# A change to a kernel

A Trainium2 kernel in raw Bass for eight cores. Each change is traced through the code before it is run; then its result is given, and at the end why.

## The inputs

From the reference program:

~~~python
kernel_name = 'mk_adaln_attn_ffn_d1_seqx_r4_9855e8'
~~~

The reference program's inputs, by name, type and shape, before any split over the cores:

~~~text
x: float32 [2, 1024, 256]
cond_1024: float32 [2, 256]
L0_cond_Wx: float32 [256, 1024]
L0_cond_Wh: float32 [256, 1024]
L0_cond_b: float32 [1024]
L0_attn_norm_w: float32 [256]
L0_attn_W_in: float32 [256, 1024]
L0_attn_conv_w: float32 [512, 1, 4]
L0_attn_conv_b: float32 [512]
L0_attn_W_x: float32 [512, 33]
L0_attn_w_dt: float32 [512]
L0_attn_b_dt: float32 [512]
L0_attn_A_log: float32 [512, 16]
L0_attn_D_param: float32 [512]
L0_attn_W_out: float32 [512, 256]
L0_cond2_w_q: float32 [256, 256]
L0_cond2_b_q: float32 [256]
L0_cond2_w_k: float32 [256, 256]
L0_cond2_b_k: float32 [256]
L0_cond2_w_v: float32 [256, 256]
L0_cond2_b_v: float32 [256]
L0_cond2_w_o: float32 [256, 256]
L0_cond2_b_o: float32 [256]
L0_cond2_w_f1: float32 [256, 1024]
L0_cond2_b_f1: float32 [1024]
L0_cond2_w_f2: float32 [1024, 256]
L0_cond2_b_f2: float32 [256]
L0_cond2_w_ada: float32 [256, 1536]
L0_cond2_b_ada: float32 [1536]
L0_ffn_w1_w: float32 [1024, 256]
L0_ffn_w1_s: float32 [1024]
L0_ffn_w2_w: float32 [1024, 256]
L0_ffn_w2_s: float32 [1024]
L0_ffn_h1_w: float32 [1024, 1024]
L0_ffn_h1_s: float32 [1024]
L0_ffn_h2_w: float32 [1024, 1024]
L0_ffn_h2_s: float32 [1024]
L0_ffn_w3_w: float32 [256, 1024]
L0_ffn_w3_s: float32 [256]
~~~

## The kernel

This version passes the check below. Parts that the changes do not touch are left out, as marked.

~~~python
import math
from contextlib import ExitStack
import numpy as np
import concourse.bass as bass
from concourse import mybir
F32 = mybir.dt.float32
F16 = mybir.dt.float16
BF16 = mybir.dt.bfloat16
I32 = mybir.dt.int32
U16 = mybir.dt.uint16
ALU = mybir.AluOpType
ACT = mybir.ActivationFunctionType
AX = mybir.AxisListType
P = 128
CORES = 8
B, T, D = 2, 1024, 256
PARTS = CORES // B
OWN = T // PARTS
KD = D // P
NT = T // P
OT = OWN // P
BANK = 512
# ... lines 23 to 30 left out
DI, DS, DCONV = 512, 16, 4
CI = DI // P
# ... lines 33 to 52 left out
    def sb(self, name, shape, dtype=F32, side="left"):
        return self.stack.enter_context(self.nc.sbuf_tensor(name, shape, dtype, side=side))
# ... lines 55 to 66 left out
def row(ap, width):
    return ap.unsqueeze(len(ap.shape)).broadcast_to(list(ap.shape) + [width])
# ... lines 69 to 71 left out
def lstm_inputs(nc, sems, A, xw, rest, low, wq, gate_scale, ident, ident_s, raw_copies, prepare, w_in, copies):
    with ExitStack() as stack:
# ... lines 74 to 95 left out
        scaled, split, rested, parted = s.sem("a_scaled"), s.sem("a_split"), s.sem("a_rested"), s.sem("a_parted")
# ... lines 97 to 102 left out
        with nc.Block() as block:
# ... lines 104 to 154 left out
            def _(act):
# ... lines 156 to 164 left out
                for k in range(KD):
                    nc.scalar.activation(w_in[:, k, :], w_in[:, k, :], ACT.Copy, scale=norm_w[:, k:k + 1]).then_inc(folded, 1)
                act.wait_ge(folded, KD)
            @block.vector
            def _(dve):
# ... lines 170 to 205 left out
                V.tensor_copy(wq[:, 0, :, :], ws[:, :, :]).then_inc(split, 1)
                dve.wait_ge(split, 1)
                V.tensor_tensor(wq[:, 1, :, :], ws[:, :, :], wq[:, 0, :, :], ALU.subtract).then_inc(split, 1)
                for n in range(1, len(PAIRS)):
                    part(n)
                dve.wait_ge(split, 2)
                dve.wait_ge(parted, len(PAIRS))
def lstm(nc, sems, A, xw, rest, low, wq, gate_scale, ident_s, hist, a_neg, differs, adaT):
    GS = SEG // 2
    HALF = 2.0 ** (HEXP - 1)
    with ExitStack() as stack:
# ... lines 217 to 247 left out
        S = [{n: recurrence.new(f"l_{n}{g}") for n in names.split()} for g in range(2)]
# ... lines 249 to 253 left out
        def run(block, first, again):
# ... lines 255 to 295 left out
            def _(act):
                act.preload_act_table_set("exp_and_others")
                if not again:
# ... lines 299 to 301 left out
                    nc.scalar.activation(a_neg[:, :, :], a_neg[:, :, :], ACT.Copy, scale=-1.0).then_inc(made, 1)
                    act.wait_ge(made, 2)
                for n, (i, j, g) in enumerate(halves):
# ... lines 305 to 321 left out
                    nc.scalar.activation(og1[:, :, seg], og[:, :, seg], ACT.Copy, scale=HALF, bias=HALF).then_inc(X["og1"], 1)
# ... lines 323 to 393 left out
        def keep(act, i, j, g, first_run):
# ... lines 395 to 397 left out
            if j >= 0:
                nc.scalar.activation(hist[:, :, seg, j], hf[:, :, seg], ACT.Copy, scale=2.0 ** -HEXP).then_inc(X["kept"], 1)
            elif j == -1:
                nc.scalar.activation(start_h[:, :, seg], hf[:, :, seg], ACT.Copy).then_inc(X["kept"], 1)
                nc.scalar.activation(start_c[:, :, seg], gates[:, 1 - i % 2, 3, :, seg], ACT.Copy).then_inc(X["kept"], 1)
# ... lines 403 to 465 left out
def prepare_mamba(pool, nc, ident, raw, made, step):
# ... lines 467 to 471 left out
    nc.gpsimd.tensor_copy(w_bc[:, :, 1, :], w_x[:, :, 0:1].broadcast_to([P, CI, 2 * DS])).then_inc(step, 1)
    nc.gpsimd.tensor_copy(sel[:, :, :], row(sel32[:, :], P)).then_inc(step, 1)
    pool.wait_ge(step, 1)
    nc.gpsimd.tensor_tensor(conv_h[:, :, 0:DCONV], conv_w[:, :, :], half[:, 0:1].unsqueeze(2).broadcast_to([P, CI, DCONV]),
                            ALU.mult).then_inc(step, 1)
    nc.gpsimd.tensor_tensor(conv_h[:, :, DCONV], conv_b[:, :], half[:, 0:1].broadcast_to([P, CI]),
                            ALU.mult).then_inc(step, 1)
    pool.wait_ge(step, 8)
    for c in range(CI):
        for tap in range(DCONV):
            nc.gpsimd.tensor_tensor(conv_d[:, c, tap, :], ident[:, :], conv_h[:, c, tap:tap + 1].broadcast_to([P, P]),
                                    ALU.mult).then_inc(step, 1)
        nc.gpsimd.tensor_tensor(par_d[:, c, :], ident[:, :], d_par[:, c:c + 1].broadcast_to([P, P]),
                                ALU.mult).then_inc(step, 1)
    pool.wait_ge(step, 8 + CI * (DCONV + 1))
def mamba(nc, sems, hist, x1, ident, W):
    L = BANK
    NCH = T // L
    assert NCH == 2
# ... lines 491 to 499 stand in the diff
    BC, DTB = (33, 31), (38, 38)
    SPLIT = ((41, 43, 45, 47, 49), (37, 38, 39, 40, 41))
    V = ((47, 48, 49, 50), (43, 44, 44, 47))
    ABS = ((49, 50, 51, 52), (48, 48, 51, 52))
    EXP = ((51, 52, 53, 54), (52, 55, 56, 56))
    LN = ((55, 56, 57, 58), (57, 59, 60, 60))
    DT = ((55, 56, 57, 58), (58, 60, 61, 62))
    U = ((57, 58, 59, 60), (59, 61, 62, 63))
    ZP = (28, 35, 40, 45)
    ZTH, Z2 = ((36, 36, 40, 40), (35, 40, 44, 51)), ((38, 39, 42, 43), (36, 41, 46, 52))
    FIRST_XP = {9: (0, 1), 10: (2,), 11: (3,)}
# ... lines 511 to 514 left out
    with ExitStack() as stack:
        s = Scope(nc, stack, sems)
        rstd = s.sb("rstd", [P, L])
        xn = s.sb("xn", [P, KD, L])
        xp = s.sb("xp", [P, CI, DCONV - 1 + T])
        cv = s.sb("cv", [P, 2, L])
        sq = cv
        th = s.sb("th", [P, 2, L])
        xc = s.sb("xc", [P, CI, L])
        parts = s.sb("bc_parts", [P, 2, L], BF16)
        rest = s.sb("bc_rest", [P, L])
        dt = s.sb("dt", [P, 2, CI, L])
# ... lines 527 to 532 stand in the diff
        state = s.sb("state", [P, DS, CI])
        mean = s.sb("mean_m", [P, P])
# ... lines 535 to 541 stand in the diff
        def fbank(j, c):
            return ps_a[:, 0, :] if j == 0 and c % 2 == 0 else ps_f[:, :]
        def bc_bank(j):
            return ps_f[:, :] if j else ps_r[:, :]
        def z_source(j, c):
            return zbank(j, c) if j else z2[:, j, c, :]
        def zbank(j, c):
            return ps_f[:, :] if j else ps_y[:, c, :]
        def last_bank(i):
            return (ps_f[:, 0:D], ps_r[:, 0:D], ps_a[:, 0, 0:D], ps_a[:, 1, 0:D])[i]
        def at(slots, t):
            return [c for c, slot in enumerate(slots) if slot == t]
        def on_pe(j, c):
            return sum(CI - e for e in EARLY[:j]) + c + 1 - EARLY[j]
        with nc.Block() as block:
            @block.sync
            def _(sp):
                sems.clear_last(sp)
            @block.tensor
            def _(pe):
                def project_in(c, bank, src):
                    for k in range(KD):
# ... lines 564 to 570 stand in the diff
                        for k in range(KD):
                            last = nc.tensor.matmul(ps_f[:, :], mean[:, :], sq[:, k, :], start=k == 0, stop=k == KD - 1)
                        last.then_inc(S["ms"], 1)
                    if t in XPROJ and j:
                        c = XPROJ.index(t)
                        pe.wait_ge(S["xn"], (j + 1) * KD)
                        if c == 0:
                            pe.wait_ge(S["rstd"], j + 1)
                        else:
                            pe.wait_ge(S["xp"], j * CI + c)
                        project_in(c, ps_f[:, :], xn)
                    for half in range(2):
                        if t - 2 * half in CONV[j][EARLY[j]:]:
                            c = CONV[j].index(t - 2 * half)
                            if half == 0:
                                pe.wait_ge(S["xp"], j * CI + (CI if c else CI - 1))
                                if c - (1 if j else 2) >= EARLY[j]:
                                    pe.wait_ge(S["cth"], j * CI + c - (0 if j else 1))
                            for tap in (2 * half, 2 * half + 1):
                                last = nc.tensor.matmul(fbank(j, c), conv_d[:, c, tap, :],
                                                        xp[:, c, j * L + tap:j * L + tap + L],
                                                        start=tap == 0, stop=tap == DCONV - 1)
                            if half:
                                last.then_inc(S["conv"], 1)
                    if t in (BC[j], BC[j] + 2):
                        if j and t == BC[j]:
                            pe.wait_ge(S["cth"], (j + 1) * CI)
                        for c in (t - BC[j], t - BC[j] + 1):
                            pe.wait_ge(S["xc"], j * CI + c + 1)
                            last = nc.tensor.matmul(bc_bank(j), w_bc[:, c, :, :].rearrange("p r n -> p (r n)"), xc[:, c, :],
                                                    start=c == 0, stop=c == CI - 1)
                        if t > BC[j]:
                            last.then_inc(S["bc"], 1)
                    if t == DTB[j]:
                        pe.wait_ge(S["split"], j * 5 + (3 if j else 1))
                        nc.tensor.matmul(ps_f[:, :], one[32:33, :], rest[32:33, :], start=True, stop=True).then_inc(S["dtp"], 1)
                def z(j, t):
                    if t in ZP:
                        c = ZP.index(t)
                        pe.wait_ge(S["xn"], (j + 1) * KD)
                        pe.wait_ge(S["xp"], (j + 1) * CI)
                        if c == 0 and j:
                            pe.wait_ge(S["x1"], j * TL)
                        elif j:
                            pe.wait_ge(S["z2"], j * CI + c)
                        for k in range(KD):
                            last = nc.tensor.matmul(zbank(j, c), w_in[:, k, DI + c * P:DI + (c + 1) * P], xn[:, k, :],
                                                    start=k == 0, stop=k == KD - 1)
                        last.then_inc(S["zp"], 1)
                def b_row(r):
                    pe.wait_ge(S["split"], (r // DS + 1) * 5)
                    if r:
                        pe.wait_ge(S["c_in"], r)
                    nc.tensor.matmul(ps_r[:, :], sel[:, r % DS, :], parts[:, r // DS, :], start=True,
# ... lines 625 to 630 stand in the diff
                    if j:
                        pe.wait_ge(S["yz"], CI * (j - 1) + c + 1)
                    else:
                        pe.wait_ge(S["z_in"], c + 1)
                    nc.tensor.matmul(ps_y[:, c, :], par_d[:, c, :], xc[:, c, :], start=True, stop=False,
                                     skip_group_check=True)
                def project(j, i):
                    bank = ps_f[:, 0:D]
                    if i == 0:
                        pe.wait_ge(S["z2"], CI * (j + 1))
                        pe.wait_ge(S["v"], CI * min(j + 2, NCH))
                    if j * TL + i:
                        pe.wait_ge(S["x1"], j * TL + i)
                    for k in range(KD):
                        nc.tensor.matmul(bank[:, k * P:(k + 1) * P], hs[j][:, k, i * P:(i + 1) * P], ident[:, :],
                                         start=k == 0, stop=False, skip_group_check=True)
                    for c in range(CI):
                        pe.wait_ge(S["yz"], j * CI + c + 1)
                        last = nc.tensor.matmul(bank, z2[:, j, c, i * P:(i + 1) * P], w_out[:, c, :],
                                                start=False, stop=c == CI - 1, skip_group_check=True)
                    last.then_inc(S["out"], 1)
                def project_last():
                    j = NCH - 1
                    pe.wait_ge(S["z2"], CI * NCH)
                    pe.wait_ge(S["x1"], j * TL)
                    pe.wait_ge(S["c_in"], ROWS)
                    pe.wait_ge(S["scan"], ROWS * CI)
                    for i in range(TL):
                        for k in range(KD):
                            nc.tensor.matmul(last_bank(i)[:, k * P:(k + 1) * P], hs[j][:, k, i * P:(i + 1) * P], ident[:, :],
                                             start=k == 0, stop=False, skip_group_check=True)
                    for c in range(CI):
                        pe.wait_ge(S["yz"], j * CI + c + 1)
                        for i in range(TL):
                            last = nc.tensor.matmul(last_bank(i), z2[:, j, c, i * P:(i + 1) * P], w_out[:, c, :],
# ... lines 666 to 686 stand in the diff
                        b_row(r + 1)
                    for c in range(CI):
                        if n == 0 and j:
                            skip(j, c)
                        if r == ROWS - 1 and c >= LAST_HC:
                            pe.wait_ge(S["hc_v"], c - LAST_HC + 1)
                        else:
                            pe.wait_ge(S["hc"], r * CI + c + 1)
                        nc.tensor.matmul(ps_y[:, c, :], ident[:, :], hc[:, c, :], start=False, stop=n == DS - 1,
                                         skip_group_check=True).then_inc(S["y"], 1)
                        if c == 1 and r + 1 < ROWS:
                            c_row(r + 1)
                        if j + 1 < NCH:
                            front(j + 1, n * CI + c)
                        if j:
                            if n * CI + c in PROJ:
                                project(j - 1, PROJ.index(n * CI + c))
                            z(j, n * CI + c)
                project_last()
            @block.scalar
            def _(act):
                def front(j, t):
                    if t == SQ:
# ... lines 710 to 722 stand in the diff
                        c = XP.index(t)
                        act.wait_ge(S["xproj"], j * CI + c + 1)
                        first = DCONV - 1 + j * L
                        nc.scalar.activation(xp[:, c, first:first + L], ps_f[:, :], ACT.Copy).then_inc(S["xp"], 1)
                    if t in CV[j]:
                        c = CV[j].index(t)
                        if c == 0:
                            act.preload_act_table_set("exp_and_others")
                            act.wait_ge(S["ms"], j + 1)
                        if c >= 2:
                            act.wait_ge(S["xc"], j * CI + c - 1)
                        half_b = conv_h[:, c, DCONV:DCONV + 1]
                        if c < EARLY[j]:
                            act.wait_ge(S["tap"], (sum(EARLY[:j]) + c + 1) * DCONV)
                            nc.scalar.activation(th[:, c % 2, :], cv[:, c, :], ACT.Tanh).then_inc(S["cth"], 1)
                        else:
                            act.wait_ge(S["conv"], on_pe(j, c))
                            nc.scalar.activation(cv[:, c % 2, :], fbank(j, c), ACT.Identity, bias=half_b).then_inc(S["cv"], 1)
                            nc.scalar.activation(th[:, c % 2, :], fbank(j, c), ACT.Tanh, bias=half_b).then_inc(S["cth"], 1)
                    for c in at(V[j], t):
                        act.wait_ge(S["dtp"], j + 1)
                        nc.scalar.activation(uu[:, j, c, :], ps_f[:, :], ACT.Identity, scale=w_dt[:, c:c + 1],
                                             bias=b_dt[:, c:c + 1]).then_inc(S["v"], 1)
                    for c in at(ABS[j], t) if j else ():
                        act.wait_ge(S["v"], j * CI + c + 1)
                        nc.scalar.activation(dt[:, j, c, :], uu[:, j, c, :], ACT.Abs).then_inc(S["abs"], 1)
                    for c in at(EXP[j], t):
                        act.wait_ge(S["abs"], j * CI + c + 1)
                        nc.scalar.activation(dt[:, j, c, :], dt[:, j, c, :], ACT.Exp, scale=-1.0).then_inc(S["exp"], 1)
                    for c in at(LN[j], t):
                        if c == 0 and j:
                            act.preload_act_table_set("natural_log_exp_and_others")
                        act.wait_ge(S["exp"], j * CI + c + 1)
                        nc.scalar.activation(dt[:, j, c, :], dt[:, j, c, :], ACT.Ln, bias=1.0).then_inc(S["soft"], 1)
                def z(j, t):
                    for c in at(ZTH[j], t):
                        if c == 0 and j:
                            act.preload_act_table_set("exp_and_others")
                        if j:
                            act.wait_ge(S["zp"], j * CI + c + 1)
                        else:
                            act.wait_ge(S["z_in"], c + 1)
                        if c < 2:
                            act.wait_ge(S["xc"], NCH * CI)
# ... lines 767 to 772 stand in the diff
                    act.wait_ge(S["c_row"], r + 1)
                    nc.scalar.activation(cb[:, r % 3, :], ps_r[:, :], ACT.Copy).then_inc(S["c_in"], 1)
                for t in range(SQ, SLOTS):
                    if t == V[0][0]:
                        front(1, SQ)
                        act.preload_act_table_set("natural_log_exp_and_others")
# ... lines 779 to 786 stand in the diff
                        i = r * CI + c
                        act.wait_ge(S["dt"], j * CI + c + 1)
                        if i >= 2:
# ... lines 790 to 797 stand in the diff
                        if c == 2 and 1 <= r <= DS * (NCH - 1):
                            act.wait_ge(S["scan"], r * CI)
                            nc.scalar.activation(state[:, (r - 1) % DS, :], hh[:, (r - 1) % 2, :, L - 1:L]
# ... lines 801 to 814 stand in the diff
                    if t in FIRST_XP and j == 0:
                        dve.wait_ge(S["rstd"], 1)
                        for c in FIRST_XP[t]:
# ... lines 818 to 829 stand in the diff
                            x = xp[:, c, j * L + tap:j * L + tap + L]
                            if tap == 0:
                                dve.wait_ge(S["xp"], j * CI + c + 1)
                                dve.wait_ge(S["ms"], j + 1)
                                nc.vector.tensor_scalar(cv[:, c, :], x, conv_h[:, c, 0:1], conv_h[:, c, DCONV:DCONV + 1],
                                                        ALU.mult, ALU.add).then_inc(S["tap"], 1)
                            else:
                                dve.wait_ge(S["tap"], (sum(EARLY[:j]) + c) * DCONV + tap)
                                nc.vector.scalar_tensor_tensor(cv[:, c, :], x, conv_h[:, c, tap:tap + 1], cv[:, c, :],
                                                               ALU.mult, ALU.add).then_inc(S["tap"], 1)
                    for c in at(XC[j], t):
                        dve.wait_ge(S["cth"], j * CI + c + 1)
                        if c >= EARLY[j]:
                            dve.wait_ge(S["cv"], on_pe(j, c))
# ... lines 844 to 846 left out
                        nc.vector.scalar_tensor_tensor(xc[:, c, :], th[:, c % 2, :], 1.0, cv[:, c % 2, :],
                                                       ALU.add, ALU.mult).then_inc(S["xc"], 1)
                    if SPLIT[j][0] <= t <= SPLIT[j][-1]:
                        hi, mid, low = parts[:, j, :], parts[64:, j, :], parts[96:, j, :]
                    if t == SPLIT[j][0]:
                        dve.wait_ge(S["bc"], j + 1)
                        if j:
                            dve.wait_ge(S["dtp"], j)
                        nc.vector.tensor_copy(rest[32:64, :], bc_bank(j)[32:64, :]).then_inc(S["split"], 1)
                    if t == SPLIT[j][1]:
                        nc.vector.tensor_copy(hi, bc_bank(j)).then_inc(S["split"], 1)
                    if t == SPLIT[j][2]:
                        dve.wait_ge(S["split"], j * 5 + 2)
                        nc.vector.tensor_tensor(rest[64:, :], bc_bank(j)[64:, :], mid, ALU.subtract).then_inc(S["split"], 1)
                    if t == SPLIT[j][3]:
                        dve.wait_ge(S["split"], j * 5 + 3)
                        nc.vector.tensor_copy(mid, rest[64:, :]).then_inc(S["split"], 1)
                    if t == SPLIT[j][4]:
                        dve.wait_ge(S["split"], j * 5 + 4)
                        nc.vector.tensor_tensor(low, rest[96:, :], low, ALU.subtract).then_inc(S["split"], 1)
                    for c in () if j else at(ABS[j], t):
                        dve.wait_ge(S["v"], c + 1)
                        nc.vector.scalar_tensor_tensor(dt[:, j, c, :], uu[:, j, c, :], -1.0, uu[:, j, c, :], ALU.mult,
                                                       ALU.max).then_inc(S["abs"], 1)
                    for c in at(DT[j], t):
                        dve.wait_ge(S["soft"], j * CI + c + 1)
                        nc.vector.scalar_tensor_tensor(dt[:, j, c, :], uu[:, j, c, :], 0.0, dt[:, j, c, :],
                                                       ALU.max, ALU.add).then_inc(S["dt"], 1)
                    for c in at(U[j], t):
                        dve.wait_ge(S["dt"], j * CI + c + 1)
                        nc.vector.tensor_tensor(uu[:, j, c, :], dt[:, j, c, :], xc[:, c, :], ALU.mult).then_inc(S["u"], 1)
                def z(j, t):
                    for c in at(Z2[j], t):
                        dve.wait_ge(S["zth"], j * CI + c + 1)
                        nc.vector.scalar_tensor_tensor(z2[:, j, c, :], th[:, c % 2, :], 1.0, z_source(j, c),
                                                       ALU.add, ALU.mult).then_inc(S["z2"], 1)
                def gate(j, c):
                    dve.wait_ge(S["y"], (j + 1) * DS * CI - CI + c + 1)
                    nc.vector.scalar_tensor_tensor(z2[:, j, c, :], ps_y[:, c, :], 0.5, z2[:, j, c, :],
                                                   ALU.mult, ALU.mult).then_inc(S["yz"], 1)
                def add_out(j, i):
                    dve.wait_ge(S["out"], j * TL + i + 1)
# ... lines 889 to 915 stand in the diff
                    if j:
                        dve.wait_ge(S["kept"], (j - 1) * DS + n + 1)
                    if r >= 2 and r <= DS * (NCH - 1) + 1:
                        dve.wait_ge(S["kept"], r - 1)
                    dve.wait_ge(S["bx"], r + 1)
# ... lines 921 to 926 stand in the diff
                                                     state[:, n, c:c + 1] if j else 0.0, ALU.mult, ALU.add).then_inc(S["scan"], 1)
                        if j + 1 < NCH:
                            front(j + 1, n * CI + c)
                        if c == 2 and r + 1 < ROWS and n < DS - 1:
                            u_times_b(r + 1)
                        if j:
                            if n * CI + c in GATE:
                                gate(j - 1, GATE.index(n * CI + c))
                            if n * CI + c in ADD:
                                add_out(j - 1, ADD.index(n * CI + c))
                        z(j, n * CI + c)
                    if r + 1 < ROWS and n == DS - 1:
                        u_times_b(r + 1)
                r = ROWS - 1
                dve.wait_ge(S["c_in"], r + 1)
                for c in range(LAST_HC, CI):
                    dve.wait_ge(S["scan"], r * CI + c + 1)
# ... lines 944 to 955 left out
H, HD, FF = 16, 16, 1024
FC = FF // P
def _beta(a, b):
    return math.exp(math.lgamma(a) + math.lgamma(b) - math.lgamma(a + b))
# ... lines 960 to 969 left out
def select_own(pool, nc, sel, quarter, own, tmp, sem):
    link = chain(pool, sem)
    for q in range(PARTS):
        pick = sel[:, q:q + 1].unsqueeze(2).broadcast_to(list(own.shape))
# ... lines 974 to 976 left out
def norm_modulate(nc, sems, tag, x, tiles, ada, shift, ident, vT, early, adaT=None, own=None):
    G = tiles // 2
    groups = [slice(b * G, (b + 1) * G) for b in range(2)]
    with ExitStack() as stack:
# ... lines 981 to 985 left out
        col = {n: s.sb(tag + n, [P, tiles]) for n in "n2 n m lp lm rn s s2v f".split()}
# ... lines 987 to 991 left out
        S = {n: s.sem(tag + n) for n in "stats mv n2 norm m logs s2v f cen mod v sq v2 r rmin ready t used".split()}
# ... lines 993 to 998 left out
        with nc.Block() as block:
# ... lines 1000 to 1014 left out
            def _(act):
# ... lines 1016 to 1027 left out
                def take_ada(*which):
                    for part in which:
                        bank = part * D // BANK
                        act.wait_ge(full, bank + 1)
                        nc.scalar.activation(ada[:, part, :], ps[:, ADA_BANK + bank, part * D % BANK:part * D % BANK + D],
                                             ACT.Copy, bias=1.0 if part in (1, 4) else 0.0).then_inc(made_ada, 1)
# ... lines 1034 to 1042 left out
                for b in range(2):
                    act.wait_ge(S["v"], b + 1)
                    nc.scalar.activation(big[:, groups[b], :], v[:, groups[b], :], ACT.Square).then_inc(S["sq"], 1)
# ... lines 1046 to 1049 left out
                for i in range(0, tiles, 2):
                    act.wait_ge(S["t"], i // 2 + 1)
                    nc.scalar.activation(
                        vT[:, :, i * P:(i + 2) * P].rearrange("p k (i t) -> p i k t", i=2),
                        ps[:, i // 2 % 8, :].rearrange("p (i k t) -> p i k t", i=2, k=KD), ACT.Copy).then_inc(S["used"], 1)
            @block.vector
            def _(dve):
# ... lines 1057 to 1079 left out
                for b, c in enumerate(cols):
# ... lines 1081 to 1087 left out
                    V.tensor_tensor(rows, rows, ada[:, shift + 1, :].unsqueeze(1).broadcast_to([P, G, D]),
                                    ALU.mult).then_inc(S["mod"], 1)
                    dve.wait_ge(S["mod"], b + 1)
                    V.tensor_tensor(rows, rows, ada[:, shift, :].unsqueeze(1).broadcast_to([P, G, D]),
                                    ALU.add).then_inc(S["v"], 1)
                for b, c in enumerate(cols):
                    dve.wait_ge(S["sq"], b + 1)
# ... lines 1095 to 1120 left out
def qkv(nc, sems, w, bias, ident16, sel, vT, qT, kT, vs, scratch, vTq, tmp, r, w_landed, late):
    NV = 2 * NT + OT
    SLOTS = NV // 2
    SB = 4
    TK = NT + OT
    with ExitStack() as stack:
        s = Scope(nc, stack, sems)
        x = s.sb("x_qkv", [P, SLOTS, 2 * D])
        sq = scratch.rearrange("p (b n) -> p b n", b=SB)
# ... lines 1130 to 1135 left out
        S = {n: s.sem("q_" + n) for n in "own own_r full x sq nh nh_used lh lf alpha_f alpha scaled v hi lo t used pad".split()}
# ... lines 1137 to 1140 left out
        with nc.Block() as block:
# ... lines 1142 to 1147 left out
            def _(pool):
                select_own(pool, nc, sel, lambda q: vT[:, :, q * OWN:(q + 1) * OWN], vTq[:, :, :], tmp[:, :, :], S["own"])
                select_own(pool, nc, sel, lambda q: r[:, q * OT:(q + 1) * OT].unsqueeze(2), rq[:, :, :], rq_tmp[:, :, :], S["own_r"])
                nc.gpsimd.memset(vs[:, :, :, HD:HD + 1], 1.0).then_inc(S["pad"], 1)
                nc.gpsimd.memset(vs[:, :, :, HD + 1:], 0.0).then_inc(S["pad"], 1)
# ... lines 1153 to 1159 left out
                pool.wait_ge(S["pad"], 2)
                pool.wait_ge(S["v"], NT)
            @block.tensor
            def _(pe):
                pe.wait_ge(w_landed, 16 * 3)
                for i in range(SLOTS):
# ... lines 1166 to 1188 left out
            def _(act):
                act.preload_act_table_set("natural_log_exp_and_others")
                for i in range(SLOTS):
# ... lines 1192 to 1194 left out
                    nc.scalar.activation(sq[:, i % SB, :], x[:, i, :], ACT.Square).then_inc(S["sq"], 1)
# ... lines 1196 to 1203 left out
                for i in range(TK):
                    act.wait_ge(S["t"], i + 1)
                    dst = kT[:, :, i * P:(i + 1) * P] if i < NT else qT[:, :, (i - NT) * P:(i - NT + 1) * P]
                    nc.scalar.activation(dst, ps_t[:, i % 2, :].rearrange("p (h t) -> p h t", t=P), ACT.Copy).then_inc(S["used"], 1)
            @block.vector
            def _(dve):
# ... lines 1210 to 1212 left out
                for i in range(SLOTS + 1):
                    if i < SLOTS:
# ... lines 1215 to 1223 left out
                    if i:
                        dve.wait_ge(S["sq"], i)
                        V.tensor_reduce(nh[:, 2 * i - 2:2 * i, :], sq[:, (i - 1) % SB, :].rearrange("p (a h d) -> p a h d", a=2, d=HD),
                                        AX.X, ALU.add).then_inc(S["nh"], 1)
                dve.wait_ge(S["nh"], SLOTS)
# ... lines 1229 to 1238 left out
                for i in range(TK):
# ... lines 1240 to 1244 left out
                    both = xi.unsqueeze(2).broadcast_to([P, H, 2, HD])
# ... lines 1246 to 1251 left out
def attention(nc, sems, qT, kT, vs, oT, glu_weights, glu_loaded, general):
# ... lines 1253 to 1256 left out
    with ExitStack() as stack:
# ... lines 1258 to 1261 left out
        S = {n: s.sem("t_" + n) for n in "s e pv used bits counted general".split()}
# ... lines 1263 to 1329 left out
def heads_out(nc, sems, ident, oT, w_o, b_o, v, lin, w_landed):
    HG = 4
    with ExitStack() as stack:
        s = Scope(nc, stack, sems)
        o = s.sb("o", [P, OT, H, PAD])
        sq = s.sb("sq_o", [P, OT, H * HD])
# ... lines 1336 to 1342 left out
        S = {n: s.sem("h_" + n) for n in "t o sq n2h alpha sq2 v n2 r ready tt used full out".split()}
        link_v, link_a = s.sem("h_link_v"), s.sem("h_link_a")
        with nc.Block() as block:
# ... lines 1346 to 1367 left out
            def _(act):
                link = chain(act, link_a)
                act.preload_act_table_set("natural_log_exp_and_others")
                for i in range(OT):
                    act.wait_ge(S["t"], i + 1)
                    nc.scalar.activation(o[:, i, :, :].rearrange("p h d -> p (h d)"), ps[:, i, :], ACT.Copy).then_inc(S["o"], 1)
                for i in range(OT):
                    act.wait_ge(S["o"], i + 1)
                    nc.scalar.activation(sq[:, i, :].rearrange("p (h d) -> p h d", d=HD), o[:, i, :, 0:HD],
                                         ACT.Square).then_inc(S["sq"], 1)
# ... lines 1378 to 1381 left out
                for i in range(OT):
                    act.wait_ge(S["v"], i + 1)
                    nc.scalar.activation(sq[:, i, :], v[:, i, :], ACT.Square).then_inc(S["sq2"], 1)
# ... lines 1385 to 1388 left out
                for i in range(OT):
                    act.wait_ge(S["tt"], i + 1)
                    nc.scalar.activation(aT[:, :, i * P:(i + 1) * P], ps_a[:, i, 0:D].rearrange("p (k t) -> p k t", k=KD),
                                         ACT.Copy).then_inc(S["used"], 1)
            @block.vector
            def _(dve):
                link = chain(dve, link_v)
                V = nc.vector
                for i in range(OT):
                    dve.wait_ge(S["o"], i + 1)
                    V.reciprocal(rden[:, i, :], o[:, i, :, HD]).then_inc(link_v, 1)
                    dve.wait_ge(S["sq"], i + 1)
                    V.tensor_reduce(nh[:, i, :], sq[:, i, :].rearrange("p (h d) -> p h d", d=HD), AX.X, ALU.add).then_inc(link_v, 1)
# ... lines 1402 to 1411 left out
                for i in range(OT):
                    dve.wait_ge(S["sq2"], i + 1)
                    V.tensor_reduce(n2[:, i:i + 1], sq[:, i, :], AX.X, ALU.add).then_inc(link_v, 1)
# ... lines 1415 to 1428 left out
def hyper_residual(nc, sems, tag, x, lin, ada, gate, out):
    with ExitStack() as stack:
        s = Scope(nc, stack, sems)
        sq = s.sb(tag + "sq", [P, OT, D])
        sx = s.sb(tag + "sx", [P, OT, D])
        w, sw, xw = (s.sb(tag + n, [P, OT, D]) for n in ("wl", "sw", "xwl"))
        col = {n: s.sb(tag + n, [P, OT]) for n in "nl x2 w2 xw rho n rn th tau y2 xy num den c1 c2".split()}
        c = {n: t[:, :] for n, t in col.items()}
        link_v, link_a = s.sem(tag + "link_v"), s.sem(tag + "link_a")
        S = {n: s.sem(tag + n) for n in "sl nl rho sx x2 w sw n2 xw xws th c1 xc out".split()}
        with nc.Block() as block:
# ... lines 1440 to 1443 left out
            def _(act):
                link = chain(act, link_a)
                act.preload_act_table_set("natural_log_exp_and_others")
                nc.scalar.activation(sq[:, :, :], lin[:, :, :], ACT.Square).then_inc(S["sl"], 1)
# ... lines 1448 to 1460 left out
                for i in range(OT):
                    nc.scalar.activation(sq[:, i, :], x[:, i, :], ACT.Copy, scale=col["c1"][:, i:i + 1]).then_inc(S["xc"], 1)
# ... lines 1463 to 1467 left out
            def _(dve):
                link = chain(dve, link_v)
                V = nc.vector
                V.tensor_tensor(w[:, :, :], lin[:, :, :], ada[:, gate, :].unsqueeze(1).broadcast_to([P, OT, D]),
                                ALU.mult).then_inc(S["w"], 1)
                dve.wait_ge(S["sl"], 1)
                link(V.tensor_reduce(c["nl"], sq[:, :, :], AX.X, ALU.add))
# ... lines 1475 to 1504 left out
                for i in range(OT):
                    dve.wait_ge(S["xc"], i + 1)
                    V.scalar_tensor_tensor(out[:, i, :], w[:, i, :], col["c2"][:, i:i + 1], sq[:, i, :], ALU.mult,
                                           ALU.add).then_inc(S["out"], 1)
                dve.wait_ge(S["out"], OT)
def feed_forward(nc, sems, w1, w2, b1, b2, vT, lin, w_landed):
    with ExitStack() as stack:
# ... lines 1512 to 1514 left out
        sq = s.sb("sq_f", [P, FC, OWN])
# ... lines 1516 to 1520 left out
        S = {n: s.sem("f_" + n) for n in "ones h h_in sq n out n2 ln r rmin lin".split()}
        with nc.Block() as block:
# ... lines 1523 to 1526 left out
            def _(pe):
# ... lines 1528 to 1536 left out
                for m in range(OT):
# ... lines 1538 to 1542 left out
                    for c in range(FC):
                        pe.wait_ge(S["sq"], c + 1)
                        last = nc.tensor.matmul(ps_n[:, m:m + 1], sq[:, c, m * P:(m + 1) * P], ones[:, :],
# ... lines 1546 to 1548 left out
            def _(act):
# ... lines 1550 to 1555 left out
                nc.scalar.activation(n2[:, :], n2[:, :], ACT.Ln).then_inc(S["ln"], 1)
                act.wait_ge(S["ln"], 1)
                nc.scalar.activation(r[:, :], n2[:, :], ACT.Exp, scale=-0.5, bias=LN_A).then_inc(S["r"], 1)
            @block.vector
            def _(dve):
# ... lines 1561 to 1563 left out
                for c in range(FC):
                    dve.wait_ge(S["h_in"], c + 1)
                    V.tensor_tensor(sq[:, c, :], h[:, c, :], h[:, c, :], ALU.mult).then_inc(S["sq"], 1)
# ... lines 1567 to 1576 left out
def glu_ffn(nc, sems, weights, weights_loaded, general, ident, x1, x3, out):
    with ExitStack() as stack:
# ... lines 1579 to 1586 left out
        S = {n: s.sem("g_" + n) for n in "t x x_rest ab sil glu prod full gelu high mid rest low o y1 y stored".split()}
        x_chunks = ps_x[:, :].rearrange("p (i k t) -> p i k t", i=OT, k=KD)
        def run(exact):
# ... lines 1590 to 1592 left out
            with ExitStack() as buffers:
                b = Scope(nc, buffers)
                xs = b.sb(f"g_x_{form_name}", [P, parts, KD, OWN], form)
                hs = [b.sb(f"g_in{i}_{form_name}", [P, parts, FC, OWN], form) for i in range(2)]
# ... lines 1597 to 1599 left out
                def chunk(i):
                    return hs[i // FC % 2][:, :, i % FC, :]
                def x_part(p):
                    return xs[:, p, :, :].rearrange("p k (i t) -> p i k t", i=OT)
                with nc.Block() as block:
# ... lines 1605 to 1668 left out
                    def _(act):
                        act.wait_ge(S["t"], 1)
                        nc.scalar.activation(x_part(0), x_chunks, ACT.Copy).then_inc(S["x"], 1)
                        act.preload_act_table_set("silu_and_others")
                        for c in range(FC + 1):
# ... lines 1674 to 1679 left out
                            if exact and c:
                                act.wait_ge(S["glu"], c)
                                nc.scalar.activation(chunk(c - 1)[:, 0, :], full[:, c - 1, :], ACT.Copy).then_inc(S["high"], 1)
# ... lines 1683 to 1748 left out
def tail(nc, sems, A, ident, sel, adaT, x1, out):
    rows_of = lambda name: A[name].rearrange("(k p) n -> p k n", p=P)
    with ExitStack() as stack:
# ... lines 1752 to 1756 left out
        specs = (("g_w1", [P, KD, FF], rows_of("w1T")), ("g_w2", [P, KD, FF], rows_of("w2T")),
                 ("g_h1", [P, FC, FF], rows_of("h1T")), ("g_h2", [P, FC, FF], rows_of("h2T")),
                 ("g_w3", [P, FC, D], rows_of("w3T")), ("g_sc", [P, 4, FC], A["ffn_s"]),
                 ("g_s3", [P, D], A["w3_s"].broadcast_to([P, D])))
        glu = [s.sb(name, shape) for name, shape, _ in specs]
        glu_loaded = stack.enter_context(nc.semaphore("glu_loaded"))
        ff_specs = (("w_f1", [P, KD, FF], rows_of("w_f1")), ("w_f2", [P, FC, D], rows_of("w_f2")), ("b_f1", [P, FC], A["b_f1"]),
                    ("b_f2", [P, D], A["b_f2"].broadcast_to([P, D])))
# ... lines 1765 to 1770 left out
        early = [(w_qkv[:, :, :], rows_of("w_qkv"), qkv_landed),
                 (b_qkv[:, :], A["b_qkv"].broadcast_to([P, 3 * D]), qkv_landed), (ident16[:, :], A["ident16"], qkv_landed),
                 (w_o[:, :, :], rows_of("w_o"), o_landed), (b_o[:, :], A["b_o"].broadcast_to([P, D]), o_landed)]
# ... lines 1774 to 1793 left out
def build(nc, A, out):
    sems = Semaphores(nc)
    with ExitStack() as stack:
# ... lines 1797 to 1802 left out
        with ExitStack() as seq:
            s2 = Scope(nc, seq)
            hist = s2.sb("hist", [P, KD, SEG, LEN])
            weights = {name: s2.sb(name, [P] + shape) for name, shape in (
                ("w_in", [KD, 2 * DI]), ("w_out", [CI, D]), ("w_dt", [CI]), ("b_dt", [CI]), ("a_neg", [CI, DS]))}
            w_bc = s2.sb("w_bc", [P, CI, 4, 2 * DS])
# ... lines 1809 to 1811 left out
            sel = s2.sb("sel", [P, 2 * DS, P], BF16)
            with ExitStack() as rec:
                s3 = Scope(nc, rec)
                raw = {name: s3.sb(name, [P] + shape) for name, shape in (
                    ("w_x", [CI, 2 * DS + 1]), ("conv_w", [CI, DCONV]), ("conv_b", [CI]), ("d_par", [CI]), ("sel32", [2 * DS]))}
# ... lines 1817 to 1862 left out
    for core in range(CORES):
# ... lines 1864 to 1873 left out
~~~

## The check

Each version is built for the chip and then run in the instruction-level simulator with its race detector on. The run must end, and the outputs must be finite and agree with the reference within bounds. A version can fail by a data race, a semaphore race, a deadlock, NaN or inf, wrong values, a read of memory that it has not written, or a refusal by the build. The simulator fills memory that was never written with NaN and refuses most reads of bytes that still belong to an earlier tile.

## Change 1, to the kernel above

~~~diff
--- before.py
+++ after.py
@@ -491,9 +491,9 @@
     ROWS = NCH * DS
     SLOTS = DS * CI
     TL = L // P
-    SQ, MS, RSTD = -8, -7, -6
-    XN = (33, 0)
-    XPROJ, XP = (1, 5, 9, 13), (7, 11, 15, 19)
+    SQ, MS, RSTD = -8, (-7, 0), (-6, 4)
+    XN_AT = 2
+    XPROJ, XP = (4, 7, 10, 13), (8, 11, 15, 19)
     CONV = ((9, 12, 16, 20), (9, 17, 22, 26))
     CV = ((20, 24, 28, 32), (16, 24, 28, 32))
     XC = ((20, 24, 28, 32), (18, 25, 29, 33))
@@ -527,6 +527,7 @@
         uu = s.sb("uu", [P, 2, CI, L])
         z2 = s.sb("z2", [P, 2, CI, L])
         cb = s.sb("cb", [P, 3, L])
+        b3 = s.sb("b3", [P, 2, L])
         bx = s.sb("bx", [P, 2, CI, L])
         hh = s.sb("hh", [P, 2, CI, L])
         hc = s.sb("hc", [P, CI, L])
@@ -535,7 +536,7 @@
         one = s.sb("one_m", [P, P])
         ps_f, ps_r, ps_a = s.ps("ps_f", [P, L]), s.ps("ps_r", [P, L]), s.ps("ps_a", [P, 2, L])
         ps_y = s.ps("ps_y", [P, CI, L])
-        names = "pad tap sq ms ln rstd xn xproj xp conv cv cth xc bc split dtp v abs exp soft dt u zp z_in zth z2 " \
+        names = "b_in bx3 pad tap sq ms ln rstd xn xproj xp conv cv cth xc bc split dtp v abs exp soft dt u zp z_in zth z2 " \
                 "b_row c_row c_in ab bx scan kept hc hc_v y yz out x1"
         S = {n: s.sem("m_" + n) for n in names.split()}
         hs = [hist[:, :, j * L:(j + 1) * L] for j in range(NCH)]
@@ -564,7 +565,7 @@
                         last = nc.tensor.matmul(bank, w_in[:, k, c * P:(c + 1) * P], src[:, k, :], start=k == 0, stop=k == KD - 1)
                     last.then_inc(S["xproj"], 1)
                 def front(j, t):
-                    if t == MS:
+                    if t == MS[j]:
                         pe.wait_ge(S["sq"], j + 1)
                         if j:
                             pe.wait_ge(S["v"], j * CI)
@@ -625,6 +626,7 @@
                                      stop=True).then_inc(S["b_row"], 1)
                 def c_row(r):
                     pe.wait_ge(S["bx"], r + 1)
+                    pe.wait_ge(S["b_in"], r + 1)
                     nc.tensor.matmul(ps_r[:, :], sel[:, DS + r % DS, :], parts[:, r // DS, :], start=True,
                                      stop=True).then_inc(S["c_row"], 1)
                 def skip(j, c):
@@ -666,21 +668,18 @@
                                                     start=False, stop=c == CI - 1, skip_group_check=True)
                             if c == CI - 1:
                                 last.then_inc(S["out"], 1)
-                project_in(0, ps_y[:, 0, :], hs[0])
                 pe.wait_ge(S["pad"], 3)
-                front(0, MS)
-                for c in range(1, CI):
+                front(0, MS[0])
+                for c in range(CI):
                     project_in(c, ps_y[:, c, :], hs[0])
-                for t in range(MS + 1, SLOTS):
+                for t in range(MS[0] + 1, SLOTS):
                     front(0, t)
                 for t in range(SLOTS):
                     z(0, t)
                 b_row(0)
-                for t in range(SQ, 0):
-                    front(1, t)
+                c_row(0)
                 for c in range(CI):
                     skip(0, c)
-                c_row(0)
                 for r in range(ROWS):
                     j, n = r // DS, r % DS
                     if r + 1 < ROWS:
@@ -710,13 +709,13 @@
                         if j:
                             act.wait_ge(S["xc"], j * CI)
                         nc.scalar.activation(sq[:, :, :], hs[j], ACT.Square).then_inc(S["sq"], 1)
-                    if t == RSTD:
+                    if t == RSTD[j]:
                         act.wait_ge(S["ms"], j + 1)
                         if j:
                             act.wait_ge(S["xn"], j * KD)
                             act.wait_ge(S["xp"], j * CI)
                         nc.scalar.activation(rstd[:, :], ps_f[:, :], ACT.Ln, bias=1e-6).then_inc(S["ln"], 1)
-                    if t == RSTD + 1:
+                    if t == RSTD[j] + (0 if j else 1):
                         act.wait_ge(S["ln"], j + 1)
                         nc.scalar.activation(rstd[:, :], rstd[:, :], ACT.Exp, scale=-0.5).then_inc(S["rstd"], 1)
                     if t in XP and j:
@@ -767,6 +766,14 @@
                         else:
                             act.wait_ge(S["z2"], j * CI + c - 1)
                         nc.scalar.activation(th[:, c % 2, :], z_source(j, c), ACT.Tanh, scale=0.5).then_inc(S["zth"], 1)
+                def b_row(r):
+                    if r >= 2:
+                        act.wait_ge(S["bx3"], r - 1)
+                    act.wait_ge(S["b_row"], r + 1)
+                    nc.scalar.activation(b3[:, r % 2, :], ps_r[:, :], ACT.Copy).then_inc(S["b_in"], 1)
+                def take_z(c):
+                    act.wait_ge(S["zp"], c + 1)
+                    nc.scalar.activation(z2[:, 0, c, :], zbank(0, c), ACT.Copy).then_inc(S["z_in"], 1)
                 def c_row(r):
                     if r >= 3:
                         act.wait_ge(S["hc"], (r - 2) * CI)
@@ -779,8 +786,7 @@
                     front(0, t)
                     if t == SQ:
                         act.preload_act_table_set("natural_log_exp_and_others")
-                front(1, RSTD)
-                front(1, RSTD + 1)
+                b_row(0)
                 for r in range(ROWS):
                     j, n = r // DS, r % DS
                     for c in range(CI):
@@ -790,8 +796,14 @@
                             act.wait_ge(S["scan"], i - 1)
                         nc.scalar.activation(ps_a[:, i % 2, :], dt[:, j, c, :], ACT.Exp,
                                              scale=a_neg[:, c, n:n + 1]).then_inc(S["ab"], 1)
+                        if c == 0 and r + 1 < ROWS and r:
+                            b_row(r + 1)
                         if c == 1:
                             c_row(r)
+                            if r == 0:
+                                for k in range(CI):
+                                    take_z(k)
+                                b_row(1)
                         if j + 1 < NCH:
                             front(j + 1, n * CI + c)
                         z(j, n * CI + c)
@@ -801,14 +813,35 @@
                                                  .rearrange("p c t -> p (c t)"), ACT.Copy).then_inc(S["kept"], 1)
             @block.gpsimd
             def _(pool):
+                def normalised(j):
+                    pool.wait_ge(S["rstd"], j + 1)
+                    if j:
+                        pool.wait_ge(S["zp"], j * CI)
+                    for k in range(KD):
+                        nc.gpsimd.tensor_tensor(xn[:, k, :], hs[j][:, k, :], rstd[:, :], ALU.mult).then_inc(S["xn"], 1)
+                def u_times_b(r):
+                    j = r // DS
+                    pool.wait_ge(S["u"], (j + 1) * CI)
+                    pool.wait_ge(S["b_in"], r + 1)
+                    if r >= 2:
+                        pool.wait_ge(S["scan"], (r - 1) * CI)
+                    nc.gpsimd.tensor_tensor(bx[:, r % 2, CI - 1, :], uu[:, j, CI - 1, :], b3[:, r % 2, :], ALU.mult).then_inc(S["bx3"], 1)
+                normalised(0)
+                u_times_b(0)
                 for r in range(ROWS):
                     pool.wait_ge(S["c_in"], r + 1)
                     for c in range(LAST_HC if r == ROWS - 1 else CI):
                         i = r * CI + c
+                        if c == 1 and r + 1 < ROWS and r % DS < DS - 1:
+                            u_times_b(r + 1)
+                        if i == XN_AT:
+                            normalised(1)
                         pool.wait_ge(S["scan"], i + 1)
                         if r:
                             pool.wait_ge(S["y"], i - CI + 1)
                         nc.gpsimd.tensor_tensor(hc[:, c, :], hh[:, r % 2, c, :], cb[:, r % 3, :], ALU.mult).then_inc(S["hc"], 1)
+                    if r + 1 < ROWS and r % DS == DS - 1:
+                        u_times_b(r + 1)
             @block.vector
             def _(dve):
                 def front(j, t):
@@ -818,12 +851,6 @@
                             dve.wait_ge(S["xproj"], c + 1)
                             nc.vector.tensor_tensor(xp[:, c, DCONV - 1:DCONV - 1 + L], ps_y[:, c, :], rstd[:, :],
                                                     ALU.mult).then_inc(S["xp"], 1)
-                    if t == XN[j]:
-                        dve.wait_ge(S["rstd"], j + 1)
-                        if j:
-                            dve.wait_ge(S["zp"], j * CI)
-                        for k in range(KD):
-                            nc.vector.tensor_tensor(xn[:, k, :], hs[j][:, k, :], rstd[:, :], ALU.mult).then_inc(S["xn"], 1)
                     for c in range(EARLY[j]):
                         if CONV[j][c] <= t < CONV[j][c] + DCONV:
                             tap = t - CONV[j][c]
@@ -889,27 +916,19 @@
                     tile = x1[:, j * TL + i, :]
                     bank = last_bank(i) if j == NCH - 1 else ps_f[:, 0:D]
                     nc.vector.tensor_tensor(tile, tile, bank, ALU.add).then_inc(S["x1"], 1)
-                def take_z(c):
-                    dve.wait_ge(S["zp"], c + 1)
-                    nc.vector.tensor_copy(z2[:, 0, c, :], zbank(0, c)).then_inc(S["z_in"], 1)
                 def u_times_b(r):
                     j = r // DS
                     dve.wait_ge(S["u"], (j + 1) * CI)
                     dve.wait_ge(S["b_row"], r + 1)
                     if r >= 2:
                         dve.wait_ge(S["scan"], (r - 1) * CI)
-                    nc.vector.tensor_tensor(bx[:, r % 2, :, :], uu[:, j, :, :],
-                                            ps_r[:, :].unsqueeze(1).broadcast_to([P, CI, L]), ALU.mult).then_inc(S["bx"], 1)
+                    nc.vector.tensor_tensor(bx[:, r % 2, 0:CI - 1, :], uu[:, j, 0:CI - 1, :],
+                                            ps_r[:, :].unsqueeze(1).broadcast_to([P, CI - 1, L]), ALU.mult).then_inc(S["bx"], 1)
                 nc.vector.memset(mean[:, :], 1.0 / D).then_inc(S["pad"], 1)
                 nc.vector.memset(one[:, :], 1.0).then_inc(S["pad"], 1)
                 nc.vector.memset(xp[:, :, 0:DCONV - 1], 0.0).then_inc(S["pad"], 1)
                 for t in range(SQ, SLOTS):
                     front(0, t)
-                    if t == ABS[0][-1]:
-                        for c in range(CI - 1):
-                            take_z(c)
-                    if t == DT[0][-1]:
-                        take_z(CI - 1)
                 u_times_b(0)
                 for r in range(ROWS):
                     j, n = r // DS, r % DS
@@ -921,6 +940,8 @@
                     for c in range(CI):
                         i = r * CI + c
                         dve.wait_ge(S["ab"], i + 1)
+                        if c == CI - 1:
+                            dve.wait_ge(S["bx3"], r + 1)
                         if r >= 2:
                             dve.wait_ge(S["hc"], i - 2 * CI + 1)
                         nc.vector.tensor_tensor_scan(hh[:, r % 2, c, :], ps_a[:, i % 2, :], bx[:, r % 2, c, :],
~~~

### Trace

1. The hunks, in the diff's order.
   - Constants: `SQ, MS, RSTD` become -8, (-7, 0), (-6, 4). `XN` becomes `XN_AT = 2`. `XPROJ` and `XP` shift.
   - Buffer `b3` [P, 2, 512] fp32 is new, 4 KiB per partition. Semaphores `b_in` and `bx3` are new.
   - PE `front` tests `MS[j]`. PE `c_row` also waits `b_in >= r + 1`.
   - PE prologue: `ms` comes before all four `project_in`, the early `front(1, ...)` loop is removed, and `c_row(0)` comes before the skips.
   - ACT: `RSTD[j]` is used, with Ln and Exp both at slot 4 for j=1. `b_row` (ps_r to b3) and `take_z` (ps_y to z2) are new and are called in the row loop.
   - Pool: `normalised` (xn) and `u_times_b` (bx chunk 3 from b3) are new.
   - DVE: the xn block and `take_z` are removed, `u_times_b` covers chunks 0..2, and the scan of c=3 waits `bx3`.

2. Prologue. PE does `front(0, -7)`: it waits `sq >= 1`, writes ps_f and increments `ms` to 1. The four projections then go to ps_y. ACT takes rstd at slots -6 and -5, giving `rstd` = 1. DVE `FIRST_XP` waits `rstd` 1 and raises `xp` to 4. Pool `normalised(0)` waits `rstd >= 1` and raises `xn` to 2. PE `z(0, t)` waits `xn >= 2` and `xp >= 4`, then raises `zp` to 4. No cycle appears here.

3. Do the engines get through `b_row(0)` and `c_row(0)`? PE `b_row(0)` waits `split >= 5`, which DVE supplies by slot 41, and increments `b_row` to 1. ACT `b_row(0)` has no `bx3` wait, sees `b_row >= 1` and raises `b_in` to 1. DVE `u_times_b(0)` waits `u >= 4` and `b_row >= 1`, then raises `bx` to 1. PE `c_row(0)` waits `bx >= 1` and `b_in >= 1` and raises `c_row` to 1. Both producers run without it, so this part progresses.

4. Bank question at the same place: ACT `b_row(r)` reads ps_r after `b_row >= r + 1`, and DVE `u_times_b(r)` reads ps_r after the same count. Is either ordered against the other? DVE does not wait `b_in`, and ACT `b_row` waits only `bx3 >= r - 1` and `b_row`. Nothing orders them at r = 0. The PSUM page of the Trainium skill counts two engines reading one bank and quadrant together as a collision. For r=0 the DVE read comes after the last `dt` and `u` operations, while the ACT copy may come straight after the last Ln, so an overlap depends on timing. This stays open as a possible B.

5. Row 0 on ACT. At i=0, `ab` becomes 1; the new `c == 0 ... and r` is false for r=0. At i=1, `ab` becomes 2. `c_row(0)` sees `c_row >= 1` and raises `c_in` to 1. `take_z` runs four times with `zp` at 4, so `z_in` = 4. `b_row(1)` then waits `b_row >= 2`. PE has passed `skip(0, c)` with `z_in >= c + 1`, and its `b_row(1)` at the top of r=0 waits `c_in >= 1`, which holds. So `b_row` = 2 and `b_in` = 2. ACT goes on to i=2, i=3 (`scan >= 1`, `scan >= 2`) and i=4 (`scan >= 3`).

6. Do the DVE scans supply those counts? Scans 0..2 need `ab` and `bx >= 1`. The scan at c=3 needs `bx3 >= 1`, which Pool `u_times_b(0)` gives before its row loop (`u >= 4`, `b_in >= 1`). At c=2 DVE does `u_times_b(1)` with `b_row >= 2`, so `bx` = 2. Row 0 of scans completes and `scan` reaches 4.

7. ACT at r=1, c=0, i=4: `ab` becomes 5, then
   `if c == 0 and r + 1 < ROWS and r:` → `b_row(r + 1)`, that is `b_row(2)`.
   It waits `bx3 >= 1`, which is met, and then `act.wait_ge(S["b_row"], r + 1)` with r=2, so `b_row >= 3`. The third increment is the PE's `b_row(2)`, issued at the top of PE row r=1. What does that one wait for? `if r: pe.wait_ge(S["c_in"], r)` gives `c_in >= 2`. `c_in` has one incrementer in the printed code, ACT `c_row`, whose second call is `c_row(1)` at ACT r=1, c=1. That stands after the blocked `b_row(2)` in ACT's own in-order stream. ACT waits for PE's third `b_row`, and PE waits for ACT's second `c_in`. The cycle closes.

8. Could a different order release it? PE order on ps_r is b0, c0, b1, c1, b2. ACT order is b0, c0, b1, b2, c1. The PE's order is fixed by its program, and one bank holds each row in turn. Both orders are fixed in the program, and no schedule swaps b2 and c1 on ACT. The hang therefore occurs on every timing.

9. Does PE even reach r=1? Pool row 0: c=0 gives `hc` = 1. At c=1, `u_times_b(1)` waits `b_in >= 2`, which is met, so `bx3` = 2, and then `hc` = 2. At i=2, `if i == XN_AT: normalised(1)` waits `rstd >= 2`. That comes from ACT `front(1, 4)`, called at ACT i=4 after `b_row(2)` in the same trip. PE at r=0, c=2 waits `hc >= 3`, which Pool gives only after `normalised(1)`. So PE stops in row 0, short of its `b_row(2)`. This is a second cycle: ACT waits PE, PE waits Pool, Pool waits ACT. Step 7's wait would block again even if this one were absent.

10. `ms` for the second half: PE `front(1, 0)` at r=0, c=0 needs `sq >= 2` and `v >= 4`. ACT gives `sq` through `front(1, SQ)` at `t == V[0][0]`, so `ms` reaches 2 and is not the cause of the stop.

11. Operands of the new instructions: Pool reads b3, uu, hist, rstd and writes bx and xn, all in SBUF. ACT reads PSUM and writes fp32 SBUF. These are legal. `b3` is written before each read through `b_in`, and its two slots are protected by `bx3 >= r - 1`. The 4 KiB growth cannot be checked against a total from the printed lines.

12. Weighing. The ps_r read overlap of ACT and DVE depends on timing and on whether the check treats two reads as a conflict. The wait of ACT `b_row(2)` ahead of `c_row(1)` and of `front(1, 4)` is certain on every schedule and falls early in the row loop. The forecast is that the run stops with ACT waiting for `b_row >= 3`, PE for `hc >= 3` and Pool for `rstd >= 2`. The lesser possibility is a reported bank conflict on ps_r.

Verdict before the run: it deadlocks (chance of passing: 2 in 100).

### Result

The version failed with a data race.

~~~text
PsumBankConflict: PSUM bank conflict (core 0): DVE READ(ps_r) and the earlier Activation READ(ps_r) both use PSUM bank 1, partitions 0-31, and nothing orders them: the earlier instruction is Activation instruction #527 and engine DVE is only synchronized with Activation instructions through #526.
Prior Instruction I-10580 : ACT Activation wait:S[m_b_row]>=1 out=[dt.float32@b3_set:[[1024, 128], [1, 512]]] in=[dt.float32@ps_r_set:[[512, 128], [1, 512]], 0, 1, 0] func=ActivationFunctionType.Copy  update:S[m_b_in]++1
Current Instruction I-11895 : DVE TensorTensor wait:S[m_b_row]>=1 out=[dt.float32@bx_set:[[4096, 128], [1, 1536]]] in=[dt.float32@uu_set:[[4096, 128], [1, 1536]], dt.float32@ps_r_set:[[512, 128], [0, 3], [1, 512]]] op=AluOpType.mult  update:S[m_bx]++1
~~~

## Trying a fix

Step 4 found this: I-10580 is ACT `b_row(0)` reading `ps_r` into `b3`, I-11895 is DVE `u_times_b(0)`, and both wait only for `m_b_row` >= 1. DVE must wait for `b_in`. Steps 7 and 9's cycles need ACT `b_row(r + 1)` placed behind `c_row(r)`.

~~~diff
--- before.py
+++ after.py
@@ -797,6 +797,4 @@
                         nc.scalar.activation(ps_a[:, i % 2, :], dt[:, j, c, :], ACT.Exp,
                                              scale=a_neg[:, c, n:n + 1]).then_inc(S["ab"], 1)
-                        if c == 0 and r + 1 < ROWS and r:
-                            b_row(r + 1)
                         if c == 1:
                             c_row(r)
@@ -804,5 +802,6 @@
                                 for k in range(CI):
                                     take_z(k)
-                                b_row(1)
+                            if r + 1 < ROWS:
+                                b_row(r + 1)
                         if j + 1 < NCH:
                             front(j + 1, n * CI + c)
@@ -920,5 +919,5 @@
                     j = r // DS
                     dve.wait_ge(S["u"], (j + 1) * CI)
-                    dve.wait_ge(S["b_row"], r + 1)
+                    dve.wait_ge(S["b_in"], r + 1)
                     if r >= 2:
                         dve.wait_ge(S["scan"], (r - 1) * CI)
~~~

`b_in` >= r + 1 follows ACT's copy, which itself follows PE's `b_row`, so DVE's read is ordered after both. ACT at slot 4n + 1 now waits for PE through slot 4n - 1. The tightest printed case is PE slot 22, which needs `cth` from ACT slot 24, before ACT's `b_row` at slot 25. `front(1, 4)` precedes `b_row(2)`, so `rstd` reaches 2. Left-out slots such as `GATE` keep some risk, as does another hidden race. Chance of passing: 80 in 100.

The patched version passed the check.

The run confirms the three hunks together in the simulator (the patched version was not run on a chip). The `b_in` wait cures the race. The moved `b_row` call was not tested alone, so the deadlock is proven by code only. At r = 0 DVE gives up starting its product beside ACT's copy.

"both wait only for `m_b_row` >= 1" is false of DVE, which also waits `u` >= 4. "The tightest printed case" is tied: PE slot 7 needs ACT slot 8, before slot 9. The slot 22 case rests on the left-out `EARLY`.

## Why change 1 failed

The deciding rule is in the message and in the PSUM page of the Trainium skill: two engines must not use one bank and quadrant together, reads included. That page measured ScalarE and VectorE reads colliding, with error status 1004 and mostly wrong data. A chip would be harmed if the two overlap.

Before the change, DVE alone read the B row from `ps_r`. The ACT read of the C row came after PE's `c_row`, issued only after `bx >= r + 1`.

The trace in hindsight. Step 4 found the exact pair and the missing wait, then left it as "an overlap depends on timing". Step 12 ranked it below the deadlock because it depended on "whether the check treats two reads as a conflict". The PSUM page counts reads against reads. The detector reports a missing order, not an actual overlap. The pair stands at r = 0, and DVE's read comes before its row loop, so it is reached before ACT can block at r = 1. Step 12's "falls early in the row loop" should have been set against that read.

The cycles of steps 7 and 9 hold by the code. Neither was seen in a run, since the race ended the first one. The patched version has neither: there `b_row(r + 1)` follows `c_row(r)`, and `b_row(2)` stands at i = 5, after `front(1, 4)` at i = 4 has raised `rstd` to 2.

Step 3 has one wrong number. `SPLIT[0]` is (41, 43, 45, 47, 49), so `split` reaches 5 at slot 49; slot 41 is its first step. The step's conclusion does not depend on it.

To carry over. When a change adds a second engine that reads a PSUM bank in the same quadrant, check that one reader is ordered after the other, directly or through a chain of waits, and not merely after the common writer. Rank such an unordered pair ahead of a deadlock if it stands earlier in the program.
